# A change to a kernel

A Trainium2 kernel in raw Bass. Each change is traced through the code before it is run; then its result is given, and at the end why.

## The inputs

From the reference program:

~~~python
kernel_name = 'mk_adaln_ffn_d2_seqx_r4_22ac69'
~~~

The reference program's inputs, by name, type and shape:

~~~text
x: float32 [8, 256, 512]
cond_2048: float32 [8, 512]
L0_cond_W_emb: float32 [512, 1024]
L0_cond_b_emb: float32 [1024]
L0_cond_g_norm: float32 [512]
L0_cond_W_qkv: float32 [512, 1536]
L0_cond_g_q: float32 [32]
L0_cond_g_k: float32 [32]
L0_cond_W_out: float32 [512, 512]
L0_ffn_w_up_q: int32 [2048, 512]
L0_ffn_w_up_scale: float32 [2048, 8]
L0_ffn_b_up: float32 [2048]
L0_ffn_w_up_lora_a: float32 [512, 16]
L0_ffn_w_up_lora_b: float32 [16, 2048]
L0_ffn_w_down_q: int32 [512, 2048]
L0_ffn_w_down_scale: float32 [512, 32]
L0_ffn_b_down: float32 [512]
L0_ffn_w_down_lora_a: float32 [2048, 16]
L0_ffn_w_down_lora_b: float32 [16, 512]
L1_cond_coupling: float32 [512, 512]
L1_cond_bias: float32 [512]
L1_ffn_Wr: float32 [512, 8]
L1_ffn_Wg: float32 [8, 512, 352]
L1_ffn_Wu: float32 [8, 512, 352]
L1_ffn_Wd: float32 [8, 352, 512]
L1_ffn_Sg: float32 [512, 1408]
L1_ffn_Su: float32 [512, 1408]
L1_ffn_Sd: float32 [1408, 512]
L1_ffn_Wsg: float32 [512, 1]
~~~

## The kernel

This version passes the check below. Parts that the changes do not touch are left out, as marked.

~~~python
import concourse.bass as bass
from concourse import mybir
from contextlib import ExitStack
F32, F16, BF16, I32 = mybir.dt.float32, mybir.dt.float16, mybir.dt.bfloat16, mybir.dt.int32
ALU = mybir.AluOpType
ACT = mybir.ActivationFunctionType
AX = mybir.AxisListType
P = 128
B, T, N = 8, 256, 512
NC = N // P
HEADS, DH = 16, 32
HPC = P // DH
H0 = 2048
HC = H0 // P
QBLOCK = 64
R = 16
PIECE = 1024
PIECES = 2 * NC * H0 // PIECE
DT, EPSILON, ALPHA, BETA, CLAMP = 0.01, 0.08, 0.7, 0.8, 20.0
def layer0(nc, dram, xs):
    ctx = ExitStack()
    with ctx:
        sb = lambda n, s, d=F32: ctx.enter_context(nc.sbuf_tensor(n, s, d))
        sem = lambda n: ctx.enter_context(nc.semaphore(n))
        w_emb = sb("w_emb", [P, NC, 2 * N])
        early = w_emb[:].rearrange("p c n -> p (c n)")
        qk = early[:, 0:2 * NC * T].rearrange("p (c a t) -> p c a t", a=2, t=T)
        pr = early[:, 2048:3072].rearrange("p (u a t) -> p u a t", u=2, a=2)
        prT = early[:, 3072:4096].rearrange("p (u a t) -> p u a t", u=2, a=2)
# ... lines 30 to 54 left out
        rs = sb("rs", [P, 2, T])
        nmax = sb("nmax", [P, 2, 2])
        psum_e = sb("psum_e", [P, HEADS, 2])
        rinv = sb("rinv", [P, HEADS, 2])
        late = sb("late", [P, 3 * NC * T])
        o = late[:, 0:1024].rearrange("p (a n) -> p a n", a=2)
        oT = late[:, 1024:2048].rearrange("p (c t) -> p c t", c=NC)
        x1 = late[:, 2048:3072].rearrange("p (c t) -> p c t", c=NC)
        lora_up, lora_dn = late[0:R, 0:N + H0], late[32:32 + R, 0:N + H0]
        bank = [ctx.enter_context(nc.psum_tensor(f"l0bank{i}", [P, 512], F32)) for i in range(8)]
        G, Rb, Ob, D = bank[0:2], bank[2:4], bank[4:6], bank[6:8]
        names = ("x_in xs_in emb_in qkv_in codes0 codes1 lora vec_in eye mm_ss mm_lora a_sqx a_rstd a_sq a_hr a_v a_exp a_up "
                 "p_nrm p_qk p_hr p_v p_s p_t p_pv p_ot p_wo p_up p_dn d_xn d_qk d_max d_pt d_o d_ot d_x1 d_x2 chain achain amps gch wo_in stage scaled").split()
        S = {n: sem("l0_" + n) for n in names}
        block = ctx.enter_context(nc.Block())
        xv = xs[:, 0:NC * B * T].rearrange("p (c b t) -> p c b t", c=NC, b=B)
        codes_in = [S["codes0"], S["codes1"]]
        RELUS = HC // 2
        def ffn_schedule():
            heads, n = [], 4
            for h in range(HEADS):
                k = 2 if h < 12 else 1
                heads.append(list(range(n, n + k)))
                n += k
            assert n == 2 * HC
            return [0, 1], [2, 3], heads
        ffn_first, ffn_second, ffn_heads = ffn_schedule()
        @block.sync
        def _(sp):
            sp.dma_start(vecs[:, 0:62], dram["vecs"]).then_inc(S["vec_in"], 16)
            sp.dma_start(b_dn[:], dram["b_dn"]).then_inc(S["vec_in"], 16)
            sp.dma_start(b_scan[:], dram["b_scan"]).then_inc(S["vec_in"], 16)
            sp.dma_start(w_emb[:], dram["w_emb"]).then_inc(S["emb_in"], 16)
            for half, factors in enumerate((lora_up, lora_dn)):
                sp.dma_start(factors, dram["lora"][half]).then_inc(S["lora"], 16)
            for h in range(PIECES):
                u = h % 2
                if h >= 2:
                    sp.wait_ge(S["stage"], h - 1)
                if h < PIECES // 2:
                    cols = slice(h % 2 * PIECE, h % 2 * PIECE + PIECE)
                    sp.dma_start(codes[u], dram["up_q"][:, h // 2, cols]).then_inc(codes_in[u], 16)
                    for half in range(2):
                        sp.dma_start(scales[u][half * 64:half * 64 + 64, :],
                                     dram["up_s"][2 * (h // 2) + half, cols].partition_broadcast(64)).then_inc(codes_in[u], 16)
                else:
                    hc = 2 * (h - PIECES // 2)
                    sp.dma_start(codes[u], dram["dn_q"][:, hc:hc + 2, :].rearrange("p a n -> p (a n)")).then_inc(codes_in[u], 16)
                    for a in range(2):
                        for half in range(2):
                            sp.dma_start(scales[u][half * 64:half * 64 + 64, a * N:(a + 1) * N],
                                         dram["dn_s"][2 * (hc + a) + half].partition_broadcast(64)).then_inc(codes_in[u], 16)
                if h == 3:
                    sp.dma_start(w_out[:], dram["w_out"]).then_inc(S["wo_in"], 16)
        @block.gpsimd
        def _(pl):
            pl.memset(ones[:], 1.0).then_inc(S["gch"], 1)
            pl.memset(ident[:], 0.0).then_inc(S["gch"], 1)
            pl.memset(headones[:], 1.0).then_inc(S["gch"], 1)
            pl.memset(eps, 1e-6).then_inc(S["gch"], 1)
            pl.wait_ge(S["gch"], 4)
            pl.affine_select(out=ident[:], in_=ident[:], compare_op=ALU.not_equal, fill=1.0, base=0,
                             pattern=[[-1, P]], channel_multiplier=1).then_inc(S["gch"], 1)
            hv = headones[:].rearrange("p (h d) -> p h d", d=DH)
            pl.affine_select(out=hv, in_=hv, compare_op=ALU.is_ge, fill=0.0, base=0,
                             pattern=[[-DH, HPC], [0, DH]], channel_multiplier=1).then_inc(S["gch"], 1)
            pl.wait_ge(S["gch"], 6)
            pl.affine_select(out=hv, in_=hv, compare_op=ALU.is_ge, fill=0.0, base=DH - 1,
                             pattern=[[DH, HPC], [0, DH]], channel_multiplier=-1).then_inc(S["eye"], 1)
        @block.scalar
        def _(act):
            act.dma_start(xv[:, :, 0, :], dram["x"][:, :, 0, :]).then_inc(S["x_in"], 16)
            act.dma_start(w_qkv[:], dram["w_qkv"]).then_inc(S["qkv_in"], 16)
            act.dma_start(xv[:, :, 1:, :], dram["x"][:, :, 1:, :]).then_inc(S["xs_in"], 16)
            act.wait_ge(S["eye"], 1)
            act.wait_ge(S["vec_in"], 48)
            act.wait_ge(S["x_in"], 16)
            nc.scalar.preload_act_table_set("natural_log_exp_and_others")
            def relu(n, j):
                act.wait_ge(S["p_up"], n * RELUS + j + 1)
                for i in range(2):
                    ins = act.activation(hid[:, 2 * j + i, :], D[j % 2][:, i * T:(i + 1) * T], ACT.Relu, bias=b_up[:, 2 * j + i:2 * j + i + 1])
                ins.then_inc(S["a_up"], 1)
            def batch(b, ffn):
                act.activation(sq[:], xv[:, :, bass.ds(b, 1), :].rearrange("p c o t -> p c (o t)"), ACT.Square).then_inc(S["a_sqx"], 1)
                act.wait_ge(S["p_nrm"], b + 1)
                act.activation(rs[:, 0, :], Rb[0][:, 0:T], ACT.Ln, scale=1.0 / N, bias=eps).then_inc(S["achain"], 1)
                act.wait_ge(S["achain"], b * 5 + 1)
                act.activation(rs[:, 1, :], rs[:, 0, :], ACT.Exp, scale=-0.5).then_inc(S["a_rstd"], 1)
                def square(c):
                    act.wait_ge(S["p_qk"], b * NC + c + 1)
                    act.activation(sqh[:, c % 2], G[c % 2][:].rearrange("p (a t) -> p a t", a=2), ACT.Square).then_inc(S["a_sq"], 1)
                square(0)
                for c in range(NC):
                    if c + 1 < NC:
                        square(c + 1)
                    act.wait_ge(S["p_hr"], b * NC + c + 1)
                    act.activation(rh[:, c % 2], Rb[c % 2][:].rearrange("p (a t) -> p a t", a=2), ACT.Ln, scale=1.0 / DH, bias=eps).then_inc(S["achain"], 1)
                    act.wait_ge(S["achain"], b * 5 + 2 + c)
                    act.activation(rh[:, c % 2], rh[:, c % 2], ACT.Exp, scale=-0.5).then_inc(S["a_hr"], 1)
                for i in range(2):
                    act.wait_ge(S["p_v"], b * 2 + i + 1)
                    act.activation(v[:, i, :], Ob[i][:], ACT.Copy).then_inc(S["a_v"], 1)
                if ffn:
                    relu(b - 1, 0)
                    relu(b - 1, 1)
                for h in range(HEADS):
                    if ffn and h:
                        for part in ffn_heads[h - 1]:
                            if part < HC and part % 2:
                                relu(b - 1, part // 2)
                    act.wait_ge(S["d_max"], b * HEADS + h + 1)
                    for qc in range(2):
                        ins = act.activation(pr[:, h % 2, qc, :], G[h % 2][:, qc * T:(qc + 1) * T], ACT.Exp,
                                             bias=nmax[:, h % 2, qc:qc + 1], accum_out=psum_e[:, h, qc:qc + 1])
                    ins.then_inc(S["a_exp"], 1)
            batch(0, False)
            act.wait_ge(S["xs_in"], 16)
            with act.Fori(1, B) as b:
                batch(b, True)
            for j in range(RELUS):
                relu(B - 1, j)
# ... lines 177 to 317 left out
        def _(dve):
            count = [0]
            def link(ins, at=None):
                count[0] += 1
                ins.then_inc(S["chain"], 1)
                dve.wait_ge(S["chain"], count[0] if at is None else at + count[0])
# ... lines 324 to 329 left out
            dve.scalar_tensor_tensor(g_q, g_q, DH ** -0.5, g_k, ALU.mult, ALU.mult).then_inc(S["amps"], 1)
            base = count[0]
            KD = 2
# ... lines 333 to 336 left out
                dve.scalar_tensor_tensor(scales[u], codes[u], 7.5, scales[u], ALU.subtract, ALU.mult).then_inc(S["scaled"], 1)
# ... lines 338 to 346 left out
            def second(n, i):
                dve.wait_ge(S["p_dn"], n * 2 + i + 1)
                for c in (2 * i, 2 * i + 1):
                    slot = xv[:, c, bass.ds(n, 1), :].rearrange("p o t -> p (o t)")
                    ins = dve.scalar_tensor_tensor(slot, D[i][:, (c % 2) * T:(c % 2 + 1) * T], bias2[:, c:c + 1], slot, ALU.add, ALU.add)
                ins.then_inc(S["d_x2"], 1)
            def batch(b, ffn):
                count[0] = 0
                at = base + b * KD
                xb = xv[:, :, bass.ds(b, 1), :].rearrange("p c o t -> p c (o t)")
                dve.wait_ge(S["a_rstd"], b + 1)
                link(dve.tensor_tensor(xn[:], xb, rs[:, 1:2, :].to_broadcast([P, NC, T]), ALU.mult), at)
                for c in range(NC):
                    ins = dve.tensor_scalar(xn[:, c, :], xn[:, c, :], amp[:, c, bass.ds(b, 1)], ss[:, NC + c, bass.ds(b, 1)], ALU.mult, ALU.add)
                ins.then_inc(S["d_xn"], 1)
                for c in range(NC):
                    dve.wait_ge(S["a_hr"], b * NC + c + 1)
                    dve.scalar_tensor_tensor(qk[:, c, 0, :], G[c % 2][:, 0:T], g_q, rh[:, c % 2, 0, :], ALU.mult, ALU.mult)
                    dve.tensor_tensor(qk[:, c, 1, :], G[c % 2][:, T:2 * T], rh[:, c % 2, 1, :], ALU.mult).then_inc(S["d_qk"], 1)
                def row_max(h):
                    dve.wait_ge(S["p_s"], b * HEADS + h + 1)
                    dve.tensor_reduce(nmax[:, h % 2, :], G[h % 2][:].rearrange("p (a t) -> p a t", a=2), AX.X, ALU.max, negate=True).then_inc(S["d_max"], 1)
                row_max(0)
                for h in range(HEADS):
                    if h + 1 < HEADS:
                        if h >= 1:
                            dve.wait_ge(S["a_exp"], b * HEADS + h)
                        row_max(h + 1)
                    dve.wait_ge(S["p_t"], b * HEADS + h + 1)
                    dve.tensor_copy(prT[:, h % 2].rearrange("p a t -> p (a t)"), Rb[h % 2][:]).then_inc(S["d_pt"], 1)
                    if not ffn:
                        restore(h)
                    elif h == HEADS - 2:
                        second(b - 1, 0)
                dve.wait_ge(S["a_exp"], (b + 1) * HEADS)
                link(dve.reciprocal(rinv[:], psum_e[:]), at)
                dve.wait_ge(S["p_pv"], b + 1)
                for qc in range(2):
                    ins = dve.tensor_tensor(o[:, qc, :].rearrange("p (h d) -> p h d", d=DH), Ob[qc][:].rearrange("p (h d) -> p h d", d=DH),
                                            rinv[:, :, qc:qc + 1].to_broadcast([P, HEADS, DH]), ALU.mult)
                ins.then_inc(S["d_o"], 1)
                if ffn:
                    second(b - 1, 1)
                for i in range(2):
                    dve.wait_ge(S["p_ot"], b * 2 + i + 1)
                    dve.tensor_copy(oT[:, 2 * i:2 * i + 2, :].rearrange("p a t -> p (a t)"), D[i][:]).then_inc(S["d_ot"], 1)
                for i in range(2):
                    dve.wait_ge(S["p_wo"], b * 2 + i + 1)
                    if i == 0:
                        dve.wait_ge(S["d_ot"], b * 2 + 2)
                    dve.tensor_tensor(x1[:, 2 * i:2 * i + 2, :].rearrange("p a t -> p (a t)"), G[i][:], oT[:, 2 * i:2 * i + 2, :].rearrange("p a t -> p (a t)"), ALU.add).then_inc(S["d_x1"], 1)
                assert count[0] == KD
            batch(0, False)
            with dve.Fori(1, B) as b:
                batch(b, True)
            for i in range(2):
                second(B - 1, i)
E1, F1, FS = 8, 352, 1408
LANES = P // E1
TE = F1 // LANES
TS = FS // P
TILES = TE + TS
G = 32
NG = T // G
GT = G * B
W = NC * B
RK = [DT / 2, DT / 2, DT, DT / 6]
SHIFT = 2.0 ** 13
def linear_terms():
    import numpy as np
    q, p, d, q2, q3, q4 = np.eye(6)
    e = EPSILON * BETA
    p2 = p + DT / 2 * e * (q - p)
    p3 = p + DT / 2 * e * (q2 - p2)
    p4 = p + DT * e * (q3 - p3)
    rows = [q + RK[0] * (d - p / BETA), q + RK[1] * (d - p2 / BETA), q + RK[2] * (d - p3 / BETA),
            (-q + q2 + 2 * q3 + q4) / 3 + RK[3] * (d - p4 / BETA),
            (-p + p2 + 2 * p3 + p4) / 3 + RK[3] * e * (q4 - p4)]
    return np.array(rows)
def layer1(nc, dram, xs, out):
    ctx = ExitStack()
    with ctx:
        sb = lambda n, s, d=F32: ctx.enter_context(nc.sbuf_tensor(n, s, d))
        sem = lambda n: ctx.enter_context(nc.semaphore(n))
        cT = sb("cT", [P, NC, N])
        chi = sb("chi", [P, NC, N], F16)
        clo = sb("clo", [P, NC, N], F16)
        kp = sb("kp", [P, 8])
        b_scan = sb("b_scan1", [P, NC])
# ... lines 436 to 442 left out
        cq, cp, cd = (sb(n, [P, 5, W]) for n in ("coef_q", "coef_p", "coef_d"))
        c2 = sb("coef2", [P, 3, W]); c3 = sb("coef3", [P, 2, W]); c4 = sb("coef4", [P, 2, W])
        A = [sb(f"lin{u}", [P, 5, W]) for u in range(2)]
        md, mp_ = (sb(n, [P, 5, W]) for n in ("from_drive", "from_p"))
        mq = sb("from_q", [P, 4, W])
        ms, ms3, ms4 = (sb(n, [P, r, W]) for n, r in (("from_q2", 3), ("from_q3", 2), ("from_q4", 2)))
        zeros = sb("zeros", [P, 512], BF16)
        trace = sb("trace", [P, NC, G, B])
        qg = sb("qg", [P, NC, GT])
        wgu = sb("wgu", [P, 2, 2, NC, P])
        wd = sb("wd", [P, 2, N])
        wr = sb("wr", [P, NC, E1 + 1])
        ident = sb("ident1", [P, P])
        lanes = sb("lanes", [P, E1])
        rt = sb("rt", [P, 2, E1 + 1]); top = sb("top", [P, 2, 8]); topi = sb("topi", [P, 2, 8], mybir.dt.uint32); topf = sb("topf", [P, 2, 8])
        ex = sb("ex", [P, 2, E1 + 1]); es = sb("es", [P, 2, 4]); msk = sb("msk", [P, 2, 2, E1]); wide = sb("wide", [P, 2, 2, P])
        neg = sb("neg", [P, 2])
        gates = sb("gates", [P, 2, GT])
        sg = sb("sg", [P, GT]); ha = sb("ha", [P, GT]); hb = sb("hb", [P, GT]); hg = sb("hg", [P, 2, GT])
        oo = sb("oo", [P, NC, G, B])
        pscan = ctx.enter_context(nc.psum_tensor("pscan", [P, NC, 2, B], F32))
        pg = ctx.enter_context(nc.psum_tensor("pg", [P, 512], F32))
        pu = ctx.enter_context(nc.psum_tensor("pu", [P, 512], F32))
        pd = [ctx.enter_context(nc.psum_tensor(f"pd{i}", [P, 512], F32)) for i in range(2)]
        pr_ = ctx.enter_context(nc.psum_tensor("prouter", [P, 512], F32))
        names = ("cin vin eye par mx kps scale_rdy linit coef th_ready t32_ready sq_ready tl_ready ic_ready q_ready clip_ready pclip_ready e_ready "
                 "traced lin_ready copied dchain pchain wg0 wg1 wd0 wd1 up_done dn_done gate_done sg_ready ha_ready hb_ready hid_ready fin out_ready stored "
                 "spseq plseq dveseq rt_mm rt_max rt_exp rt_wide rt_tr gates_ready rchain rachain").split()
        S = {n: sem("l1_" + n) for n in names}
        wsem = [S["wg0"], S["wg1"]]; dsem = [S["wd0"], S["wd1"]]
        block = ctx.enter_context(nc.Block())
        v3 = lambda ap: ap.rearrange("p (c b) -> p c b", b=B)
        xv = xs[:, 0:NC * B * T].rearrange("p (c b t) -> p c b t", c=NC, b=B)
        def drive(t):
            return xs[:, bass.ds(t, NC * B * T)].rearrange("p (c b t) -> p c b t", c=NC, b=B)[:, :, :, 0]
        coefs = linear_terms()
        def walk(eng, before, step, after):
            with eng.Fori(0, G // 2) as i:
                for u in range(2):
                    step(None, i, u, 2 * i + u, True, False)
            with eng.Fori(0, NG - 1) as seg:
                before(seg)
                for u in range(2):
                    step(seg, 0, u, G + seg * G + u, True, True)
                with eng.Fori(1, G // 2) as i:
                    for u in range(2):
                        step(seg, i, u, G + seg * G + 2 * i + u, True, True)
                after(seg)
            before(NG - 1)
            for u in range(2):
                step(NG - 1, 0, u, None, False, True)
            with eng.Fori(1, G // 2) as i:
                for u in range(2):
                    step(NG - 1, i, u, None, False, True)
            after(NG - 1)
        def is_first(i, u):
            return isinstance(i, int) and i == 0 and u == 0
        def gate_row(i, u):
            return (i * 3) // 32 if u else (i * 3 - 3) // 32
        @block.sync
        def _(sp):
            sp.dma_start(cT[:], dram["coupling"]).then_inc(S["cin"], 16)
            sp.dma_start(b_scan[:], dram["b_scan"]).then_inc(S["vin"], 16)
            sp.dma_start(wr[:], dram["w_router"]).then_inc(S["vin"], 16)
            sp.dma_start(state[0][:], dram["cond"]).then_inc(S["vin"], 16)
            sp.dma_start(qraw[:], dram["cond"]).then_inc(S["vin"], 16)
            def load(tile, slot, done):
                sp.wait_ge(S["up_done"], done)
                sp.sem_inc(S["spseq"], 1)
                sp.dma_start(wgu[:, slot].rearrange("p a c f -> p (a c f)"),
                             dram["w_tiles"][bass.ds(tile, 1), :, 0:2 * N].rearrange("o p n -> (o p) n")).then_inc(wsem[slot], 16)
                sp.wait_ge(S["dn_done"], done)
                sp.sem_inc(S["spseq"], 1)
                sp.dma_start(wd[:, slot, :],
                             dram["w_tiles"][bass.ds(tile, 1), :, 2 * N:3 * N].rearrange("o p n -> (o p) n")).then_inc(dsem[slot], 16)
            with sp.Fori(0, NG) as seg:
                done = seg * TILES + 2
                load(0, 0, done)
                load(1, 1, done - 1)
                with sp.Fori(1, G // 2) as i:
                    for u in range(2):
                        load(2 * i + u, u, done + 2 * i + u - 1)
                load(TILES - 1, 0, done + TILES - 2)
                sp.wait_ge(S["out_ready"], seg * NC + NC + 1)
                sp.sem_inc(S["spseq"], 1)
                sp.dma_start(out[:, :, bass.ds(seg * G, G), :], oo[:]).then_inc(S["stored"], 16)
            sp.wait_ge(S["stored"], 16 * (NG + 1))
        @block.gpsimd
        def _(pl):
# ... lines 532 to 551 left out
            K = 7
            def next_linear(t, u, k, at, pclips):
                dv = drive(t).unsqueeze(1).to_broadcast([P, 5, NC, B])
                pl.tensor_tensor(md[:].rearrange("p r (c b) -> p r c b", b=B), dv, cd[:].rearrange("p r (c b) -> p r c b", b=B), ALU.mult).then_inc(S["pchain"], 1)
                pl.wait_ge(S["pclip_ready"], pclips)
                pl.tensor_tensor(mp_[:], rows(pst[:], 5), cp[:], ALU.mult).then_inc(S["pchain"], 1)
                pl.wait_ge(S["pchain"], at + k + 2)
                pl.tensor_tensor(A[u][:], md[:], mp_[:], ALU.add).then_inc(S["lin_ready"], 1)
                pl.wait_ge(S["lin_ready"], t + 1)
                pl.sem_inc(S["plseq"], 1)
            next_linear(0, 0, 0, 0, 1)
            def step(seg, i, u, t, scan, tile):
# ... lines 564 to 567 left out
                pl.tensor_tensor(mq[:], rows(state[0][:], 4), cq[:, 1:5, :], ALU.mult).then_inc(S["pchain"], 1)
# ... lines 569 to 571 left out
                pl.tensor_tensor(ms[:], rows(state[1][:], 3), c2[:], ALU.mult).then_inc(S["pchain"], 1)
                pl.wait_ge(S["e_ready"], t * 3 + 1)
                pl.sem_inc(S["plseq"], 1)
                pl.wait_ge(S["pchain"], at + 2)
                pl.tensor_tensor(A[u][:, 2:5, :], A[u][:, 2:5, :], ms[:], ALU.add).then_inc(S["e_ready"], 1)
                pl.wait_ge(S["q_ready"], t * 4 + 3)
                pl.tensor_tensor(ms3[:], rows(state[2][:], 2), c3[:], ALU.mult).then_inc(S["pchain"], 1)
                pl.wait_ge(S["e_ready"], t * 3 + 2)
                pl.sem_inc(S["plseq"], 1)
                pl.wait_ge(S["pchain"], at + 3)
                pl.tensor_tensor(A[u][:, 3:5, :], A[u][:, 3:5, :], ms3[:], ALU.add).then_inc(S["pchain"], 1)
                pl.wait_ge(S["q_ready"], t * 4 + 4)
                pl.sem_inc(S["plseq"], 1)
                pl.wait_ge(S["pchain"], at + 4)
                pl.tensor_tensor(ms4[:], rows(state[3][:], 2), c4[:], ALU.mult).then_inc(S["pchain"], 1)
                pl.wait_ge(S["pchain"], at + 5)
                pl.tensor_tensor(A[u][:, 3:5, :], A[u][:, 3:5, :], ms4[:], ALU.add).then_inc(S["e_ready"], 1)
                pl.wait_ge(S["e_ready"], t * 3 + 3)
                pl.sem_inc(S["plseq"], 1)
# ... lines 591 to 593 left out
        def _(act):
            act.wait_ge(S["scale_rdy"], 1)
            nc.scalar.preload_act_table_set("exp_and_others")
            def step(seg, i, u, t, scan, tile):
                for s in range(4):
                    if scan:
                        src = qraw if s == 0 else state[s]
                        act.wait_ge(S["q_ready"], t * 4 + s + 1)
                        act.activation(th[:, :, 0, :], v3(src[:]), ACT.Tanh).then_inc(S["th_ready"], 1)
                        act.activation(t32[:], src[:], ACT.Tanh).then_inc(S["t32_ready"], 1)
                        if s == 0:
                            act.wait_ge(S["clip_ready"], t + 1)
                        act.activation(sq[:], state[s][:], ACT.Square).then_inc(S["sq_ready"], 1)
                    if tile and s == 2:
                        silu(seg * TILES + 2 * i + u)
            def silu(n):
                act.wait_ge(S["gate_done"], n + 1)
                act.activation(sg[:], pg[:, 0:GT], ACT.Tanh, scale=0.5).then_inc(S["sg_ready"], 1)
            def before(seg):
                act.wait_ge(S["traced"], seg * G + G)
                act.wait_ge(S["up_done"], seg * TILES + 2)
                act.activation(qg[:], trace[:].rearrange("p c t b -> p c (t b)"), ACT.Copy).then_inc(S["copied"], 1)
                act.wait_ge(S["rt_max"], seg + 1)
                for c in range(2):
                    act.activation(ex[:, c, 0:E1], rt[:, c, 0:E1], ACT.Exp, bias=neg[:, c:c + 1], accum_out=es[:, c, 0:1])
                    ins = act.activation(ex[:, c, E1:E1 + 1], rt[:, c, E1:E1 + 1], ACT.Exp, scale=-1.0)
                ins.then_inc(S["rt_exp"], 1)
            walk(act, before, step, lambda seg: silu(seg * TILES + TILES - 1))
        @block.tensor
        def _(pe):
            mm = nc.tensor.matmul
            pe.wait_ge(S["eye"], 2)
            pe.wait_ge(S["vin"], 64)
            pe.wait_ge(S["scale_rdy"], 1)
            pe.wait_ge(S["coef"], 1)
            pe.sem_inc(S["up_done"], 2)
            pe.sem_inc(S["dn_done"], 2)
            def gate(slot, n, ks):
                if 0 in ks:
                    pe.wait_ge(wsem[slot], 16 * loads(slot, n))
                    pe.wait_ge(S["ha_ready"], n[0] * TILES + n[1] + 1)
                for k in ks:
                    ins = mm(pg[:, 0:GT], wgu[:, slot, 0, k, :], qg[:, k, :], start=(k == 0), stop=(k == NC - 1))
                if NC - 1 in ks:
                    ins.then_inc(S["gate_done"], 1)
            def up(slot, n, ks):
                if 0 in ks:
                    pe.wait_ge(S["hb_ready"], n[0] * TILES + n[1] + 1)
                for k in ks:
                    ins = mm(pu[:, 0:GT], wgu[:, slot, 1, k, :], qg[:, k, :], start=(k == 0), stop=(k == NC - 1))
                if NC - 1 in ks:
                    ins.then_inc(S["up_done"], 1)
            def down(slot, seg, j, dloads, ms_):
                if 0 in ms_:
                    pe.wait_ge(S["hid_ready"], seg * TILES + j + 1)
                    pe.wait_ge(dsem[slot], dloads)
                for m in ms_:
                    ins = mm(pd[m // 2][:, (m % 2) * GT:(m % 2 + 1) * GT], wd[:, slot, m * P:(m + 1) * P], hg[:, slot, :],
                             start=False, stop=False, skip_group_check=True)
                if NC - 1 in ms_:
                    ins.then_inc(S["dn_done"], 1)
            def loads(slot, n):
                seg, i = n[0], n[2]
                return seg * (17 if slot == 0 else 16) + i + 1
            def down_loads(u, seg, i):
                return 16 * (seg * 17 + i + 1) if u else 16 * (seg * 16 + i)
            def step(seg, i, u, t, scan, tile):
                if tile:
                    n = (seg, 2 * i + u, i)
# ... lines 663 to 682 left out
            def before(seg):
                pe.wait_ge(S["copied"], seg + 1)
                for c in range(2):
                    for k in range(NC):
                        ins = mm(pr_[:, 16 * c:16 * c + E1 + 1], qg[:, k, c * P:(c + 1) * P], wr[:, k, :], start=(k == 0), stop=(k == NC - 1))
                ins.then_inc(S["rt_mm"], 1)
                pe.wait_ge(S["out_ready"], seg * NC + 1)
                for i in range(2):
                    mm(pd[i][:], zeros[:, 0:P], zeros[:], start=True, stop=False, skip_group_check=True)
                pe.wait_ge(S["rt_wide"], seg + 1)
                for r in range(2):
                    for c in range(2):
                        ins = nc.tensor.transpose(pr_[:, r * GT + c * P:r * GT + (c + 1) * P], wide[:, c, r, :], ident[:])
                ins.then_inc(S["rt_tr"], 1)
# ... lines 697 to 704 left out
        def _(dve):
            setup = [0]
            def link(ins):
                setup[0] += 1
                ins.then_inc(S["rchain"], 1)
                dve.wait_ge(S["rchain"], setup[0])
            dve.wait_ge(S["cin"], 16)
            dve.tensor_reduce(kp[:, 0:1], cT[:].rearrange("p c n -> p (c n)"), AX.X, ALU.max, apply_absolute_value=True).then_inc(S["mx"], 1)
            dve.wait_ge(S["par"], 1)
            link(dve.tensor_scalar(kp[:, 1:2], kp[:, 1:2], 2.0 ** -100, None, ALU.max))
            ki = kp[:].bitcast(I32)
            link(dve.tensor_scalar(ki[:, 2:3], ki[:, 1:2], 0x7F800000, None, ALU.bitwise_and))
            link(dve.reciprocal(kp[:, 3:4], kp[:, 2:3]))
            link(dve.tensor_scalar(kp[:, 3:4], kp[:, 3:4], SHIFT, None, ALU.mult))
            for s in range(4):
                link(dve.tensor_scalar(kp[:, 4 + s:5 + s], kp[:, 2:3], RK[s] / SHIFT, None, ALU.mult))
            link(dve.tensor_scalar(chi[:], cT[:], kp[:, 3:4], None, ALU.mult))
            link(dve.scalar_tensor_tensor(clo[:], cT[:], kp[:, 3:4], chi[:], ALU.mult, ALU.subtract))
            dve.wait_ge(S["vin"], 64)
            link(dve.tensor_scalar(unshift[:], b_scan[:], -1.0, ALPHA / BETA, ALU.mult, ALU.add))
            dve.tensor_scalar(pst[:], state[0][:], BETA, ALPHA, ALU.mult, ALU.subtract).then_inc(S["pclip_ready"], 1)
            dve.sem_inc(S["scale_rdy"], 1)
            dve.sem_inc(S["q_ready"], 1)
            dve.sem_inc(S["clip_ready"], 1)
            dve.sem_inc(S["ha_ready"], 1)
            dve.sem_inc(S["hb_ready"], 1)
            dve.sem_inc(S["out_ready"], 1)
            dve.sem_inc(S["stored"], 16)
            K = 13
            def step(seg, i, u, t, scan, tile):
                k = [0]
                def chain(ins):
                    k[0] += 1
                    ins.then_inc(S["dchain"], 1)
                    dve.wait_ge(S["dchain"], t * K + k[0])
                for s in range(4):
                    bulk = tile and not is_first(i, u)
                    if bulk and not scan and s < 2:
                        (hidden_up, hidden_gate)[s](seg, 2 * i + u - 1, 1 - u, gate_row(i, u))
                    if scan:
                        nxt = state[s + 1] if s < 3 else qraw
                        dve.wait_ge(S["t32_ready"], t * 4 + s + 1)
                        dve.tensor_tensor(th[:, :, 1, :], v3(t32[:]), th[:, :, 0, :], ALU.subtract).then_inc(S["tl_ready"], 1)
                        dve.wait_ge(S["sq_ready"], t * 4 + s + 1)
                        chain(dve.scalar_tensor_tensor(cub[:], sq[:], -3.0, state[s][:], ALU.add, ALU.mult))
                        if s == 0:
                            chain(dve.scalar_tensor_tensor(base[:], cub[:], -RK[s] / 3, state[0][:], ALU.mult, ALU.add))
                            dve.wait_ge(S["lin_ready"], t + 1)
                            chain(dve.tensor_tensor(base[:], base[:], A[u][:, 0, :], ALU.add))
                            if bulk:
# ... lines 755 to 760 left out
                        if s == 3:
                            dve.tensor_scalar(pst[:], A[u][:, 4, :], BETA * CLAMP - ALPHA, -BETA * CLAMP - ALPHA, ALU.min, ALU.max).then_inc(S["pclip_ready"], 1)
                        dve.wait_ge(S["ic_ready"], t * 4 + s + 1)
                        chain(dve.scalar_tensor_tensor(v3(part[:]), pscan[:, :, 1, :], kp[:, 4 + s:5 + s], v3(base[:]), ALU.mult, ALU.add))
                        dve.scalar_tensor_tensor(v3(nxt[:]), pscan[:, :, 0, :], kp[:, 4 + s:5 + s], v3(part[:]), ALU.mult, ALU.add).then_inc(S["q_ready"], 1)
                        if s == 3:
                            dve.wait_ge(S["q_ready"], t * 4 + 5)
                            dve.tensor_scalar(state[0][:], qraw[:], CLAMP, -CLAMP, ALU.min, ALU.max).then_inc(S["clip_ready"], 1)
                            dve.tensor_scalar(trace[:, :, bass.ds(2 * i + u, 1), :].rearrange("p c o b -> p c (o b)"), v3(qraw[:]), CLAMP, -CLAMP, ALU.min, ALU.max).then_inc(S["traced"], 1)
                    if tile and s == 2:
                        act_gate(seg * TILES + 2 * i + u)
            def act_gate(n):
                dve.wait_ge(S["sg_ready"], n + 1)
                dve.scalar_tensor_tensor(ha[:], sg[:], 1.0, pg[:, 0:GT], ALU.add, ALU.mult).then_inc(S["ha_ready"], 1)
            def hidden_up(seg, j, slot, row):
                n = seg * TILES + j
                dve.wait_ge(S["up_done"], n + 3)
                dve.wait_ge(S["ha_ready"], n + 2)
                dve.tensor_tensor(hb[:], ha[:], pu[:, 0:GT], ALU.mult).then_inc(S["hb_ready"], 1)
            def hidden_gate(seg, j, slot, row):
                n = seg * TILES + j
                dve.wait_ge(S["hb_ready"], n + 2)
                dve.wait_ge(S["dn_done"], n + 2 if isinstance(j, int) and j == 0 else n + 1)
                g = gates[:, bass.ds(row, 1), :].rearrange("p o t -> p (o t)") if not isinstance(row, int) else gates[:, row, :]
                dve.tensor_tensor(hg[:, slot, :], hb[:], g, ALU.mult).then_inc(S["hid_ready"], 1)
            RL = 10
            def before(seg):
                k = [0]
                base_ = setup[0]
                def chain(ins, wait=True):
                    k[0] += 1
                    ins.then_inc(S["rchain"], 1)
                    if wait:
                        dve.wait_ge(S["rchain"], base_ + seg * RL + k[0])
                dve.wait_ge(S["copied"], seg + 1)
                dve.wait_ge(S["rt_mm"], seg + 1)
                chain(dve.tensor_copy(rt[:], pr_[:, 0:32].rearrange("p (c e) -> p c e", c=2)[:, :, 0:E1 + 1]))
                dve.sem_inc(S["dveseq"], 1)
                for c in range(2):
                    ins = dve.max(top[:, c, :], rt[:, c, 0:E1])
                chain(ins)
                dve.sem_inc(S["dveseq"], 1)
                for c in range(2):
                    dve.max_index(topi[:, c, :], top[:, c, :], rt[:, c, 0:E1])
                dve.tensor_scalar(neg[:], top[:, :, 0:1].rearrange("p c o -> p (c o)"), -1.0, None, ALU.mult).then_inc(S["rt_max"], 1)
                dve.wait_ge(S["rt_max"], seg + 1)
                chain(dve.tensor_copy(topf[:], topi[:]))
                for c in range(2):
                    ins = dve.tensor_scalar(msk[:, c, 0, :], lanes[:], topf[:, c, 0:1], None, ALU.is_equal)
                chain(ins)
                for c in range(2):
                    ins = dve.scalar_tensor_tensor(msk[:, c, 1, :], lanes[:], topf[:, c, 1:2], msk[:, c, 0, :], ALU.is_equal, ALU.add)
                chain(ins)
                dve.wait_ge(S["rt_exp"], seg + 1)
                chain(dve.tensor_scalar(es[:, :, 1:2], es[:, :, 0:1], 2.0, None, ALU.mult), False)
                chain(dve.tensor_scalar(es[:, :, 2:3], ex[:, :, E1:E1 + 1], 1.0, 2.0, ALU.add, ALU.mult))
                chain(dve.reciprocal(es[:, :, 1:3], es[:, :, 1:3]))
                for c in range(2):
                    ins = dve.scalar_tensor_tensor(msk[:, c, 0, :], msk[:, c, 1, :], es[:, c, 1:2], ex[:, c, 0:E1], ALU.mult, ALU.mult)
                chain(ins)
                for c in range(2):
                    dve.tensor_copy(wide[:, c, 0, :].rearrange("p (e r) -> p e r", r=LANES), msk[:, c, 0, :].unsqueeze(2).to_broadcast([P, E1, LANES]))
                    ins = dve.tensor_copy(wide[:, c, 1, :], es[:, c, 2:3].to_broadcast([P, P]))
                ins.then_inc(S["rt_wide"], 1)
                dve.wait_ge(S["rt_tr"], seg + 1)
                chain(dve.tensor_copy(gates[:].rearrange("p a t -> p (a t)"), pr_[:]))
                dve.sem_inc(S["dveseq"], 1)
                assert k[0] == RL, k
            def after(seg):
                hidden_up(seg, TILES - 2, 1, 1)
                hidden_gate(seg, TILES - 2, 1, 1)
                act_gate(seg * TILES + TILES - 1)
                hidden_up(seg, TILES - 1, 0, 1)
                hidden_gate(seg, TILES - 1, 0, 1)
                dve.wait_ge(S["dn_done"], seg * TILES + TILES + 2)
                dve.wait_ge(S["stored"], 16 * seg + 16)
                for c in range(NC):
                    dve.scalar_tensor_tensor(oo[:, c], pd[c // 2][:, (c % 2) * GT:(c % 2 + 1) * GT].rearrange("p (t b) -> p t b", b=B), unshift[:, c:c + 1],
                                             xv[:, c, :, bass.ds(seg * G, G)].rearrange("p b t -> p t b"), ALU.add, ALU.add).then_inc(S["out_ready"], 1)
            walk(dve, before, step, after)
def build(nc, dram, out):
    with nc.sbuf_tensor("xs", [P, NC * B * T + T], F32) as xs:
        layer0(nc, dram, xs)
        layer1(nc, dram, xs, out)
def arranged(inputs, np):
    g = lambda n: np.asarray(inputs[n])
    rows = lambda a: a.reshape(a.shape[0] // P, P, *a.shape[1:])
    part = lambda a: np.moveaxis(rows(a), 0, 1)
    up_q, dn_q = g("L0_ffn_w_up_q").T, g("L0_ffn_w_down_q").T
    a = {
        "x": np.ascontiguousarray(part(g("x").transpose(2, 0, 1))),
        "w_emb": part(g("L0_cond_W_emb")), "w_qkv": part(g("L0_cond_W_qkv")), "w_out": part(g("L0_cond_W_out")),
        "up_q": part(up_q), "dn_q": part(dn_q), "up_s": g("L0_ffn_w_up_scale").T, "dn_s": g("L0_ffn_w_down_scale").T,
        "lora": np.stack([np.concatenate([g("L0_ffn_w_up_lora_a").T, g("L0_ffn_w_up_lora_b")], 1),
                          np.concatenate([g("L0_ffn_w_down_lora_a").T, g("L0_ffn_w_down_lora_b")], 1)]),
        "vecs": np.concatenate([part(g("cond_2048").T).reshape(P, NC * B), part(g("L0_cond_b_emb")), part(g("L0_cond_g_norm")),
                                part(g("L0_ffn_b_up")), np.tile(g("L0_cond_g_q"), HPC)[:, None], np.tile(g("L0_cond_g_k"), HPC)[:, None]], 1),
        "b_dn": part(g("L0_ffn_b_down")), "b_scan": part(g("L1_cond_bias")),
    }
    def columns(e, s):
        mixed = g(e).reshape(E1, N, TE, LANES).transpose(2, 1, 0, 3).reshape(TE, NC, P, P)
        shared = g(s).reshape(NC, P, TS, P).transpose(2, 0, 1, 3)
        return np.concatenate([mixed, shared], 0).transpose(0, 2, 1, 3).reshape(TILES, P, N)
    down = np.concatenate([g("L1_ffn_Wd").reshape(E1, TE, LANES, N).transpose(1, 0, 2, 3).reshape(TE, P, N), g("L1_ffn_Sd").reshape(TS, P, N)], 0)
    a["w_tiles"] = np.concatenate([columns("L1_ffn_Wg", "L1_ffn_Sg"), columns("L1_ffn_Wu", "L1_ffn_Su"), down], 2)
    a["coupling"] = part(g("L1_cond_coupling").T)
    a["cond"] = part(g("cond_2048").T).reshape(P, W)
    a["w_router"] = part(np.concatenate([g("L1_ffn_Wr"), g("L1_ffn_Wsg")], 1))
    return {k: np.ascontiguousarray(v) for k, v in a.items()}
def kernel(**inputs):
# ... lines 871 to 875 left out
    arrays, dram = {}, {}
    for name, a in arranged(inputs, _np).items():
        arrays[f"in_{name}"] = a
        dram[name] = nc.dram_tensor(f"in_{name}", a.shape, _mybir.dt.from_np(a.dtype), kind="ExternalInput").ap()
    out = nc.dram_tensor("out", (P, NC, T, B), _mybir.dt.float32, kind="ExternalOutput").ap()
# ... lines 881 to 884 left out
~~~

## The check

Each version is built for the chip and then run in the instruction-level simulator with its race detector on. The run must end, and the outputs must be finite and agree with the reference within bounds. A version can fail by a data race, a semaphore race, a deadlock, NaN or inf, wrong values, a read of memory that it has not written, or a refusal by the build. The simulator fills memory that was never written with NaN and refuses most reads of bytes that still belong to an earlier tile. The race detector takes semaphore waits and drains, with what follows from them, as order. Queue order serves between TensorE's matmuls and transposes, except in the row-tile case below; on another engine it does not order a compute instruction's write after an earlier compute instruction's read, whatever the distance. It also counts as data races, when nothing orders them, two engines on one PSUM bank and 32-partition quadrant, reads included; two matmuls from different row tiles of one tiling mode into one bank and quadrant; and two Pool instructions in which different Q7 cores both read or both write the same 16 partitions, the cores being counted from each operand's start partition. A wait on an engine's compute instruction covers its earlier compute instructions. Most reads of SBUF or PSUM bytes last written under another tensor's name are refused, padding included.

## Change 1, to the kernel above

~~~diff
--- before.py
+++ after.py
@@ -6,6 +6,12 @@
 ACT = mybir.ActivationFunctionType
 AX = mybir.AxisListType
 P = 128
+E1, F1, FS = 8, 352, 1408
+LANES = P // E1
+TE = F1 // LANES
+TS = FS // P
+TILES = TE + TS
+Q_BITS = 8
 B, T, N = 8, 256, 512
 NC = N // P
 HEADS, DH = 16, 32
@@ -17,7 +23,7 @@
 PIECE = 1024
 PIECES = 2 * NC * H0 // PIECE
 DT, EPSILON, ALPHA, BETA, CLAMP = 0.01, 0.08, 0.7, 0.8, 20.0
-def layer0(nc, dram, xs):
+def layer0(nc, dram, xs, wk, w_split):
     ctx = ExitStack()
     with ctx:
         sb = lambda n, s, d=F32: ctx.enter_context(nc.sbuf_tensor(n, s, d))
@@ -61,14 +67,17 @@
         oT = late[:, 1024:2048].rearrange("p (c t) -> p c t", c=NC)
         x1 = late[:, 2048:3072].rearrange("p (c t) -> p c t", c=NC)
         lora_up, lora_dn = late[0:R, 0:N + H0], late[32:32 + R, 0:N + H0]
+        half_in = [sb(f"half_in{a}", [P, N]) for a in range(2)]
+        half_out = [sb(f"half_out{a}", [P, 2, N], F16) for a in range(2)]
         bank = [ctx.enter_context(nc.psum_tensor(f"l0bank{i}", [P, 512], F32)) for i in range(8)]
         G, Rb, Ob, D = bank[0:2], bank[2:4], bank[4:6], bank[6:8]
         names = ("x_in xs_in emb_in qkv_in codes0 codes1 lora vec_in eye mm_ss mm_lora a_sqx a_rstd a_sq a_hr a_v a_exp a_up "
-                 "p_nrm p_qk p_hr p_v p_s p_t p_pv p_ot p_wo p_up p_dn d_xn d_qk d_max d_pt d_o d_ot d_x1 d_x2 chain achain amps gch wo_in stage scaled").split()
+                 "p_nrm p_qk p_hr p_v p_s p_t p_pv p_ot p_wo p_up p_dn d_xn d_qk d_max d_pt d_o d_ot d_x1 d_x2 chain achain amps gch wo_in stage scaled half_in0 half_in1 half_out0 half_out1 half_read half_split gmax seq plseq plmul summed").split()
         S = {n: sem("l0_" + n) for n in names}
         block = ctx.enter_context(nc.Block())
         xv = xs[:, 0:NC * B * T].rearrange("p (c b t) -> p c b t", c=NC, b=B)
         codes_in = [S["codes0"], S["codes1"]]
+        half_loaded, half_stored = [S["half_in0"], S["half_in1"]], [S["half_out0"], S["half_out1"]]
         RELUS = HC // 2
         def ffn_schedule():
             heads, n = [], 4
@@ -106,8 +115,28 @@
                                          dram["dn_s"][2 * (hc + a) + half].partition_broadcast(64)).then_inc(codes_in[u], 16)
                 if h == 3:
                     sp.dma_start(w_out[:], dram["w_out"]).then_inc(S["wo_in"], 16)
+            def load_half(tile, a, reads):
+                sp.wait_ge(S["half_read"], reads)
+                sp.sem_inc(S["seq"], 1)
+                sp.dma_start(half_in[a][:], dram["w_tiles"][bass.ds(tile, 1), :, a * N:(a + 1) * N].rearrange("o p n -> (o p) n")).then_inc(half_loaded[a], 16)
+            with sp.Fori(0, TILES) as tile:
+                for a in range(2):
+                    load_half(tile, a, 2 * tile + a + 1)
+            with sp.Fori(0, TILES) as tile:
+                for a in range(2):
+                    load_half(tile, a, 2 * TILES + 2 * tile + a + 1)
+                for a in range(2):
+                    sp.wait_ge(S["half_split"], 2 * tile + a + 1)
+                    sp.sem_inc(S["seq"], 1)
+                    sp.dma_start(w_split[bass.ds(tile, 1), :, a * 2 * N:(a + 1) * 2 * N].rearrange("o p n -> (o p) n"),
+                                 half_out[a][:].rearrange("p h n -> p (h n)")).then_inc(half_stored[a], 16)
+            for a in range(2):
+                sp.wait_ge(half_stored[a], 16 * TILES + 16)
         @block.gpsimd
         def _(pl):
+            pl.sem_inc(S["half_read"], 2)
+            for a in range(2):
+                pl.sem_inc(half_stored[a], 16)
             pl.memset(ones[:], 1.0).then_inc(S["gch"], 1)
             pl.memset(ident[:], 0.0).then_inc(S["gch"], 1)
             pl.memset(headones[:], 1.0).then_inc(S["gch"], 1)
@@ -121,6 +150,48 @@
             pl.wait_ge(S["gch"], 6)
             pl.affine_select(out=hv, in_=hv, compare_op=ALU.is_ge, fill=0.0, base=DH - 1,
                              pattern=[[DH, HPC], [0, DH]], channel_multiplier=-1).then_inc(S["eye"], 1)
+            bound, size = half_out[0][:].rearrange("p h n -> p (h n)").bitcast(F32), half_out[1][:].rearrange("p h n -> p (h n)").bitcast(F32)
+            pl.memset(bound, 0.0).then_inc(S["summed"], 1)
+            with pl.Fori(0, TILES) as tile:
+                for a in range(2):
+                    n = 2 * tile + a
+                    pl.wait_ge(half_loaded[a], 16 * tile + 16)
+                    pl.wait_ge(S["summed"], n + 1)
+                    pl.sem_inc(S["plseq"], 1)
+                    pl.tensor_scalar(size.bitcast(I32), half_in[a][:].bitcast(I32), 0x7FFFFFFF, None, ALU.bitwise_and).then_inc(S["half_read"], 1)
+                    pl.wait_ge(S["half_read"], n + 3)
+                    pl.tensor_tensor(bound, bound, size, ALU.add).then_inc(S["summed"], 1)
+            pl.wait_ge(S["summed"], 2 * TILES + 1)
+            steps = [0]
+            def link(ins):
+                steps[0] += 1
+                ins.then_inc(S["gmax"], 1)
+                pl.wait_ge(S["gmax"], steps[0])
+            width = N // 2
+            while width >= 1:
+                one, other = bound[:, 0:width], bound[:, width:2 * width]
+                link(pl.tensor_tensor(one, one, other, ALU.subtract))
+                link(pl.tensor_scalar(one, one, 0.0, None, ALU.max))
+                link(pl.tensor_tensor(one, one, other, ALU.add))
+                width //= 2
+            link(pl.tensor_copy(wk[:, 2:3], bound[:, 0:1]))
+            link(pl.partition_all_reduce(wk[:, 2:3], wk[:, 2:3], P, bass.bass_isa.ReduceOp.max))
+            link(pl.tensor_scalar(wk[:, 2:3], wk[:, 2:3], 2.0 ** -100, None, ALU.max))
+            ki = wk[:].bitcast(I32)
+            link(pl.tensor_scalar(ki[:, 2:3], ki[:, 2:3], 0x7F800000, None, ALU.bitwise_and))
+            link(pl.tensor_scalar(ki[:, 0:1], ki[:, 2:3], -1.0, float((254 + 13) << 23), ALU.mult, ALU.add))
+            link(pl.tensor_scalar(ki[:, 1:2], ki[:, 2:3], float((13 + Q_BITS) << 23), None, ALU.subtract))
+            with pl.Fori(0, TILES) as tile:
+                for a in range(2):
+                    pl.wait_ge(half_loaded[a], 16 * (TILES + tile) + 16)
+                    pl.wait_ge(half_stored[a], 16 * tile + 16)
+                    pl.sem_inc(S["plseq"], 1)
+                    pl.tensor_scalar(half_out[a][:, 0, :], half_in[a][:], wk[:, 0:1], None, ALU.mult)
+                    pl.tensor_scalar(half_in[a][:], half_in[a][:], wk[:, 0:1], None, ALU.mult).then_inc(S["plmul"], 1)
+                    pl.wait_ge(S["plmul"], 2 * tile + a + 1)
+                    pl.tensor_tensor(half_out[a][:, 1, :], half_in[a][:], half_out[a][:, 0, :], ALU.subtract).then_inc(S["half_split"], 1)
+                    pl.wait_ge(S["half_split"], 2 * tile + a + 1)
+                    pl.sem_inc(S["half_read"], 1)
         @block.scalar
         def _(act):
             act.dma_start(xv[:, :, 0, :], dram["x"][:, :, 0, :]).then_inc(S["x_in"], 16)
@@ -401,11 +472,6 @@
                 batch(b, True)
             for i in range(2):
                 second(B - 1, i)
-E1, F1, FS = 8, 352, 1408
-LANES = P // E1
-TE = F1 // LANES
-TS = FS // P
-TILES = TE + TS
 G = 32
 NG = T // G
 GT = G * B
@@ -423,7 +489,7 @@
             (-q + q2 + 2 * q3 + q4) / 3 + RK[3] * (d - p4 / BETA),
             (-p + p2 + 2 * p3 + p4) / 3 + RK[3] * e * (q4 - p4)]
     return np.array(rows)
-def layer1(nc, dram, xs, out):
+def layer1(nc, dram, xs, wk, w_split, out):
     ctx = ExitStack()
     with ctx:
         sb = lambda n, s, d=F32: ctx.enter_context(nc.sbuf_tensor(n, s, d))
@@ -449,7 +515,8 @@
         zeros = sb("zeros", [P, 512], BF16)
         trace = sb("trace", [P, NC, G, B])
         qg = sb("qg", [P, NC, GT])
-        wgu = sb("wgu", [P, 2, 2, NC, P])
+        qh = sb("qh", [P, 2, NC, GT], F16)
+        wgu = sb("wgu", [P, 2, 2, 2, NC, P], F16)
         wd = sb("wd", [P, 2, N])
         wr = sb("wr", [P, NC, E1 + 1])
         ident = sb("ident1", [P, P])
@@ -466,7 +533,7 @@
         pd = [ctx.enter_context(nc.psum_tensor(f"pd{i}", [P, 512], F32)) for i in range(2)]
         pr_ = ctx.enter_context(nc.psum_tensor("prouter", [P, 512], F32))
         names = ("cin vin eye par mx kps scale_rdy linit coef th_ready t32_ready sq_ready tl_ready ic_ready q_ready clip_ready pclip_ready e_ready "
-                 "traced lin_ready copied dchain pchain wg0 wg1 wd0 wd1 up_done dn_done gate_done sg_ready ha_ready hb_ready hid_ready fin out_ready stored "
+                 "traced lin_ready copied q_high q_low dchain pchain wg0 wg1 wd0 wd1 up_done dn_done gate_done sg_ready ha_ready hb_ready hid_ready fin out_ready stored "
                  "spseq plseq dveseq rt_mm rt_max rt_exp rt_wide rt_tr gates_ready rchain rachain").split()
         S = {n: sem("l1_" + n) for n in names}
         wsem = [S["wg0"], S["wg1"]]; dsem = [S["wd0"], S["wd1"]]
@@ -509,8 +576,8 @@
             def load(tile, slot, done):
                 sp.wait_ge(S["up_done"], done)
                 sp.sem_inc(S["spseq"], 1)
-                sp.dma_start(wgu[:, slot].rearrange("p a c f -> p (a c f)"),
-                             dram["w_tiles"][bass.ds(tile, 1), :, 0:2 * N].rearrange("o p n -> (o p) n")).then_inc(wsem[slot], 16)
+                sp.dma_start(wgu[:, slot].rearrange("p a h c f -> p (a h c f)"),
+                             w_split[bass.ds(tile, 1), :, :].rearrange("o p n -> (o p) n")).then_inc(wsem[slot], 16)
                 sp.wait_ge(S["dn_done"], done)
                 sp.sem_inc(S["spseq"], 1)
                 sp.dma_start(wd[:, slot, :],
@@ -608,10 +675,11 @@
                         silu(seg * TILES + 2 * i + u)
             def silu(n):
                 act.wait_ge(S["gate_done"], n + 1)
-                act.activation(sg[:], pg[:, 0:GT], ACT.Tanh, scale=0.5).then_inc(S["sg_ready"], 1)
+                act.activation(sg[:], pg[:, 0:GT], ACT.Tanh, scale=wk[:, 3:4]).then_inc(S["sg_ready"], 1)
             def before(seg):
                 act.wait_ge(S["traced"], seg * G + G)
                 act.wait_ge(S["up_done"], seg * TILES + 2)
+                act.activation(qh[:, 0], trace[:].rearrange("p c t b -> p c (t b)"), ACT.Copy, scale=2.0 ** Q_BITS).then_inc(S["q_high"], 1)
                 act.activation(qg[:], trace[:].rearrange("p c t b -> p c (t b)"), ACT.Copy).then_inc(S["copied"], 1)
                 act.wait_ge(S["rt_max"], seg + 1)
                 for c in range(2):
@@ -628,19 +696,24 @@
             pe.wait_ge(S["coef"], 1)
             pe.sem_inc(S["up_done"], 2)
             pe.sem_inc(S["dn_done"], 2)
+            def split_product(dst, slot, a, ks):
+                for k in ks:
+                    for w, q in ((0, 0), (0, 1), (1, 0)):
+                        ins = mm(dst[:, 0:GT], wgu[:, slot, a, w, k, :], qh[:, q, k, :],
+                                 start=(k == 0 and w == q), stop=(k == NC - 1 and w == 1))
+                return ins
             def gate(slot, n, ks):
                 if 0 in ks:
                     pe.wait_ge(wsem[slot], 16 * loads(slot, n))
                     pe.wait_ge(S["ha_ready"], n[0] * TILES + n[1] + 1)
-                for k in ks:
-                    ins = mm(pg[:, 0:GT], wgu[:, slot, 0, k, :], qg[:, k, :], start=(k == 0), stop=(k == NC - 1))
+                    pe.wait_ge(S["q_low"], n[0] + 1)
+                ins = split_product(pg, slot, 0, ks)
                 if NC - 1 in ks:
                     ins.then_inc(S["gate_done"], 1)
             def up(slot, n, ks):
                 if 0 in ks:
                     pe.wait_ge(S["hb_ready"], n[0] * TILES + n[1] + 1)
-                for k in ks:
-                    ins = mm(pu[:, 0:GT], wgu[:, slot, 1, k, :], qg[:, k, :], start=(k == 0), stop=(k == NC - 1))
+                ins = split_product(pu, slot, 1, ks)
                 if NC - 1 in ks:
                     ins.then_inc(S["up_done"], 1)
             def down(slot, seg, j, dloads, ms_):
@@ -723,6 +796,7 @@
             dve.wait_ge(S["vin"], 64)
             link(dve.tensor_scalar(unshift[:], b_scan[:], -1.0, ALPHA / BETA, ALU.mult, ALU.add))
             dve.tensor_scalar(pst[:], state[0][:], BETA, ALPHA, ALU.mult, ALU.subtract).then_inc(S["pclip_ready"], 1)
+            link(dve.tensor_scalar(wk[:, 3:4], wk[:, 1:2], 0.5, None, ALU.mult))
             dve.sem_inc(S["scale_rdy"], 1)
             dve.sem_inc(S["q_ready"], 1)
             dve.sem_inc(S["clip_ready"], 1)
@@ -776,13 +850,13 @@
                 n = seg * TILES + j
                 dve.wait_ge(S["up_done"], n + 3)
                 dve.wait_ge(S["ha_ready"], n + 2)
-                dve.tensor_tensor(hb[:], ha[:], pu[:, 0:GT], ALU.mult).then_inc(S["hb_ready"], 1)
+                dve.scalar_tensor_tensor(hb[:], pu[:, 0:GT], wk[:, 1:2], ha[:], ALU.mult, ALU.mult).then_inc(S["hb_ready"], 1)
             def hidden_gate(seg, j, slot, row):
                 n = seg * TILES + j
                 dve.wait_ge(S["hb_ready"], n + 2)
                 dve.wait_ge(S["dn_done"], n + 2 if isinstance(j, int) and j == 0 else n + 1)
                 g = gates[:, bass.ds(row, 1), :].rearrange("p o t -> p (o t)") if not isinstance(row, int) else gates[:, row, :]
-                dve.tensor_tensor(hg[:, slot, :], hb[:], g, ALU.mult).then_inc(S["hid_ready"], 1)
+                dve.scalar_tensor_tensor(hg[:, slot, :], hb[:], wk[:, 1:2], g, ALU.mult, ALU.mult).then_inc(S["hid_ready"], 1)
             RL = 10
             def before(seg):
                 k = [0]
@@ -792,6 +866,9 @@
                     ins.then_inc(S["rchain"], 1)
                     if wait:
                         dve.wait_ge(S["rchain"], base_ + seg * RL + k[0])
+                dve.wait_ge(S["q_high"], seg + 1)
+                dve.wait_ge(S["up_done"], seg * TILES + 2)
+                dve.scalar_tensor_tensor(qh[:, 1], trace[:].rearrange("p c t b -> p c (t b)"), 2.0 ** Q_BITS, qh[:, 0], ALU.mult, ALU.subtract).then_inc(S["q_low"], 1)
                 dve.wait_ge(S["copied"], seg + 1)
                 dve.wait_ge(S["rt_mm"], seg + 1)
                 chain(dve.tensor_copy(rt[:], pr_[:, 0:32].rearrange("p (c e) -> p c e", c=2)[:, :, 0:E1 + 1]))
@@ -839,9 +916,10 @@
                                              xv[:, c, :, bass.ds(seg * G, G)].rearrange("p b t -> p t b"), ALU.add, ALU.add).then_inc(S["out_ready"], 1)
             walk(dve, before, step, after)
 def build(nc, dram, out):
-    with nc.sbuf_tensor("xs", [P, NC * B * T + T], F32) as xs:
-        layer0(nc, dram, xs)
-        layer1(nc, dram, xs, out)
+    w_split = nc.dram_tensor("w_split", (TILES, P, 4 * N), F16, kind="Internal").ap()
+    with nc.sbuf_tensor("xs", [P, NC * B * T + T], F32) as xs, nc.sbuf_tensor("wk", [P, 4], F32) as wk:
+        layer0(nc, dram, xs, wk, w_split)
+        layer1(nc, dram, xs, wk, w_split, out)
 def arranged(inputs, np):
     g = lambda n: np.asarray(inputs[n])
     rows = lambda a: a.reshape(a.shape[0] // P, P, *a.shape[1:])
~~~

### Trace

1. Hunks in order.
 - E1, F1, FS, LANES=16, TE=22, TS=11, TILES=33 move up; `Q_BITS = 8` is new.
 - `layer0` takes `wk` and `w_split`. It gains `half_in[0..1]` ([P,512] F32) and `half_out[0..1]` ([P,2,512] F16), plus semaphores half_in0/1, half_out0/1, half_read, half_split, gmax, seq, plseq, plmul, summed.
 - SP: two 33-trip loops load halves of `w_tiles`; the second also stores `half_out` to `w_split`.
 - Pool: a sum of absolute values, a fold and partition reduction into `wk` columns 0..2, then a scale-and-split loop.
 - `layer1`: `qh` F16 is new and `wgu` becomes F16 with a high/low axis; q_high and q_low are added; loads read `w_split`.
 - ACT: `silu` scale becomes `wk[:, 3:4]`; `qh[:, 0]` is written.
 - PE: three products per k into `pg` and `pu`.
 - DVE: `wk[:, 3:4]` is written, `hb` and `hg` take `wk[:, 1:2]`, and `qh[:, 1]` is written.
 - `build`: allocates `w_split` (Internal) and `wk`.

2. Sizes. `half_in` adds 2×2048 = 4096 bytes per partition and `half_out` 2×(2×512×2) = 4096. `wgu` was 2·2·4·128·4 = 8192 bytes and is now 2·2·2·4·128·2 = 8192. `qh` adds 2·4·256·2 = 4096. Some allocations are unprinted, so the total cannot be formed. The bitcast of `half_out[a]` to F32 gives 1024/2 = 512 columns, matching `half_in`.

3. First SP/Pool loop. `pl.sem_inc(S["half_read"], 2)` opens SP's waits for 1 and 2. Trip tile=0, a=0: `half_loaded[0]` ≥ 16, `summed` ≥ 1 from the memset, AND into `size`, half_read becomes 3, wait n+3 = 3, add, summed becomes 2. Tile=16, a=1 (n=33): summed ≥ 34, half_read reaches 36. Last, n=65: half_read reaches 68, summed 67 against `2 * TILES + 1` = 67. Can SP overwrite `half_in[0]` early? Its tile=1 load waits for 3, which is exactly the read at n=0. Only one DMA per half_loaded semaphore is in flight, because the next load needs the read that itself followed the full count.

4. Fold. Each of `one`/`other` at widths 256..1 computes max(one−other,0)+other, every instruction followed by a wait on `gmax`. `bound` holds sums of magnitudes, at least as large as each magnitude, so the maximum bounds all weights up to rounding.

5. Exponent arithmetic. With e the biased exponent, column 0 becomes (267−e)<<23, the value 2^(13−(e−127)). Column 1 becomes (e−21)<<23, the value 2^((e−127)−21). VectorE-style fp32 arithmetic would be exact, since every term is a small integer times 2^23. The floor 2^-100 gives e ≥ 27, so 267−e ≤ 240 fits a positive int32. Scaled weights stay below 2^14, and `qh` at most 20·256 = 5120, both inside fp16. Is each operation legal on Pool? `partition_all_reduce` is cross-partition work fit for GpSimd. On an int32 `bitwise_and` there the Trainium skill does not say; nothing printed refuses it.

6. Second loop counts. SP tile=0 waits half_read ≥ 67 and 68; the value is 68. Pool waits `half_loaded[a]` ≥ 16·33+16 = 544, the 34th load, and `half_stored[a]` ≥ 16, preset. After the split, `half_split` = 1 and half_read = 69; SP's tile=1, a=0 load waits for 66+2+0+1 = 69. SP stores wait for half_split 1 and 2. Pool at tile=1 needs half_stored 32, the store issued before the tile=1 load. Last trip: loads wait for 131 and 132, and stores bring half_stored to 16+528 = 544, equal to `16 * TILES + 16`. No cycle appears, and the stores have landed before the layer ends.

7. Same loop, instruction by instruction, Pool on Pool. First: `pl.tensor_scalar(half_out[a][:, 0, :], half_in[a][:], wk[:, 0:1], None, ALU.mult)` reads all of `half_in[a]` and carries no increment. Next: `pl.tensor_scalar(half_in[a][:], half_in[a][:], wk[:, 0:1], None, ALU.mult).then_inc(S["plmul"], 1)` writes all of `half_in[a]`. Does any wait stand between them? None: the wait on `plmul` comes after the second. The waits before the first concern the load and the store. This is a write after an earlier read on the Pool queue, ordered by queue position only. The check states that queue order on an engine other than TensorE does not order that pair. It occurs at tile=0, a=0 and on all 66 trips.

8. Could the core split excuse it? Both instructions start at partition 0 with 128 partitions, so each core meets its own 16 partitions in both, and on the chip each core would go through them in turn. That helps the values, but by the stated rule queue order on Pool does not order a write after an earlier read, whatever the distance. The finding of step 7 stands: nothing but queue position orders the pair.

9. The rest of that loop. The subtract reads `half_in` and `half_out[a][:,0]`; the wait on plmul covers both producers. SP's store waits half_split, covering both halves of `half_out`. The next load waits half_read, incremented after the half_split wait. These close.

10. `qh`. ACT writes `qh[:, 0]` after traced and up_done ≥ seg·33+2, so every prior gate and up product is complete. DVE's read of `qh[:, 0]` in the earlier segment precedes the later traced increments. DVE waits q_high, then writes `qh[:, 1]`, then signals q_low; PE's gate waits q_low ≥ seg+1, and up follows gate on the queue. DVE's later rewrites of `trace` come after `rchain` waits that cover its earlier read. ACT's read of `trace` for `qh` precedes `copied`, which DVE awaits.

11. PE. Order (0,0),(0,1),(1,0): start is true only for k=0 with (0,0), since (1,1) is absent; stop is at k=3 with (1,0). Both operands are F16, with layout a,h,c,f matching the stored columns a·1024 + h·512. One accumulation group per bank at a time.

12. Scales. `pg` holds gate/wk1; `sg` = tanh(0.5·wk1·pg) is right. `ha` keeps one factor, `hb` removes the one from `pu`, and `hg` removes the one from `pg`. `wk[:, 3:4]` is written before `scale_rdy`, which ACT awaits; the added `link` enters `setup[0]`, which `base_` reads later. Values would match.

13. Weighing. Counts, arithmetic, `qh` hand-offs and DRAM order hold. The one fault is the in-place scaling of `half_in[a]` right behind an unawaited Pool read of the same bytes, present on every schedule from tile 0, before layer 1 begins. Legality of Pool's integer AND is the remaining doubt and is weaker. The forecast is a data race reported on `half_in`.

Verdict before the run: it fails with a data race (chance of passing: 12 in 100).

### Result

The version was refused by the build.

~~~text
AssertionError: tensor_scalar on nc.gpsimd: op0=bitwise_and and op1=bypass must each be one of bypass, add, subtract, mult, max, min, is_equal, is_gt, is_ge, is_le, is_lt, the Pool engine's TENSOR_SCALAR op set (neuron-cc: NCC_IXCG966 "Instruction engine check failed (Pool)"; a bit-vector op pair is a Vector-engine-only form there, NCC_IBIR766). not_equal and the bit-vector ops run on nc.vector.tensor_scalar; divide, pow, mod and abs_max on neither engine's tensor_scalar
  line 959, in kernel: build(nc, dram, out)
  line 921, in build: layer0(nc, dram, xs, wk, w_split)
  line 135, in layer0: @block.gpsimd
  line 161, in _: pl.tensor_scalar(size.bitcast(I32), half_in[a][:].bitcast(I32), 0x7FFFFFFF, None, ALU.bitwise_and).then_inc(S["half_read"], 1)
~~~

## Trying a fix

The build stops at `pl.tensor_scalar(size.bitcast(I32), ...)`: the Pool engine's TENSOR_SCALAR set holds add, subtract, mult, max, min and comparisons, and no bit operation. Change 1 brought that line in, and `link(pl.tensor_scalar(ki[:, 2:3], ki[:, 2:3], 0x7F800000, None, ALU.bitwise_and))` would be refused next. This repair supplies a magnitude and a leading power of two by Pool arithmetic. Moving them to VectorE would weave 66 trips into its batch program. The magnitude is 2·max(x, 0) − x. For positive fp32 x, q = x·(2^23 + 1), rounded, less q·(1 − 2^-24), rounded, is the power of two at or below x, with mantissa bits zero. Separately, step 7's write to `half_in[a]` behind its reader is unawaited, so a counted wait is added there.

~~~diff
--- before.py
+++ after.py
@@ -157,10 +157,12 @@
                     n = 2 * tile + a
                     pl.wait_ge(half_loaded[a], 16 * tile + 16)
-                    pl.wait_ge(S["summed"], n + 1)
+                    pl.wait_ge(S["summed"], 4 * tile + 2 * a + 1)
                     pl.sem_inc(S["plseq"], 1)
-                    pl.tensor_scalar(size.bitcast(I32), half_in[a][:].bitcast(I32), 0x7FFFFFFF, None, ALU.bitwise_and).then_inc(S["half_read"], 1)
+                    pl.tensor_scalar(size, half_in[a][:], 0.0, 2.0, ALU.max, ALU.mult).then_inc(S["summed"], 1)
+                    pl.wait_ge(S["summed"], 4 * tile + 2 * a + 2)
+                    pl.tensor_tensor(size, size, half_in[a][:], ALU.subtract).then_inc(S["half_read"], 1)
                     pl.wait_ge(S["half_read"], n + 3)
                     pl.tensor_tensor(bound, bound, size, ALU.add).then_inc(S["summed"], 1)
-            pl.wait_ge(S["summed"], 2 * TILES + 1)
+            pl.wait_ge(S["summed"], 4 * TILES + 1)
             steps = [0]
             def link(ins):
@@ -179,5 +181,7 @@
             link(pl.tensor_scalar(wk[:, 2:3], wk[:, 2:3], 2.0 ** -100, None, ALU.max))
             ki = wk[:].bitcast(I32)
-            link(pl.tensor_scalar(ki[:, 2:3], ki[:, 2:3], 0x7F800000, None, ALU.bitwise_and))
+            link(pl.tensor_scalar(wk[:, 3:4], wk[:, 2:3], 2.0 ** 23 + 1.0, None, ALU.mult))
+            link(pl.tensor_scalar(wk[:, 1:2], wk[:, 3:4], 1.0 - 2.0 ** -24, None, ALU.mult))
+            link(pl.tensor_tensor(wk[:, 2:3], wk[:, 3:4], wk[:, 1:2], ALU.subtract))
             link(pl.tensor_scalar(ki[:, 0:1], ki[:, 2:3], -1.0, float((254 + 13) << 23), ALU.mult, ALU.add))
             link(pl.tensor_scalar(ki[:, 1:2], ki[:, 2:3], float((13 + Q_BITS) << 23), None, ALU.subtract))
@@ -187,7 +191,8 @@
                     pl.wait_ge(half_stored[a], 16 * tile + 16)
                     pl.sem_inc(S["plseq"], 1)
-                    pl.tensor_scalar(half_out[a][:, 0, :], half_in[a][:], wk[:, 0:1], None, ALU.mult)
+                    pl.tensor_scalar(half_out[a][:, 0, :], half_in[a][:], wk[:, 0:1], None, ALU.mult).then_inc(S["plmul"], 1)
+                    pl.wait_ge(S["plmul"], 4 * tile + 2 * a + 1)
                     pl.tensor_scalar(half_in[a][:], half_in[a][:], wk[:, 0:1], None, ALU.mult).then_inc(S["plmul"], 1)
-                    pl.wait_ge(S["plmul"], 2 * tile + a + 1)
+                    pl.wait_ge(S["plmul"], 4 * tile + 2 * a + 2)
                     pl.tensor_tensor(half_out[a][:, 1, :], half_in[a][:], half_out[a][:, 0, :], ALU.subtract).then_inc(S["half_split"], 1)
                     pl.wait_ge(S["half_split"], 2 * tile + a + 1)
~~~

No bit operation is left on Pool. `summed` rises twice a trip and ends at 1 + 132 = `4 * TILES + 1`; `plmul` ends at 132; `half_read` keeps its counts. The scratch columns 1 and 3 of `wk` are rewritten later, and no memory is added. The refusal came early, so a later one may be hidden: Pool's int32 exponent lines, the partition reduction, or the space total. These weigh more than the new counts. Chance of passing: 60 in 100.

The patched version passed the check.

The pass confirms that the arithmetic forms of the magnitude and the power of two build and keep the values within bounds; the patched version was not run on a chip. The patch cures the fault. It spends one more Pool instruction and one more wait on each magnitude, two more instructions on the power of two, and a wait between the two scalings of `half_in[a]`. That the pair without the last of these waits is unordered follows from the check's stated rule and not from a report. No other Pool bit operation is printed.

## Why change 1 failed

The rule comes from the build's message: on Pool, both ops of a `tensor_scalar` have to lie in a fixed set of arithmetic and comparison ops, and the bit-vector ops run on `nc.vector.tensor_scalar`. Before the change, the printed exponent masking stood in layer 1 on `dve`, where that form is allowed, and Pool had no part in scaling the weights.

On a chip. The build refuses this version, so no program exists and nothing reaches a chip.

The trace in hindsight. Step 5 went wrong. It asked whether `bitwise_and` is legal on Pool and closed with "nothing printed refuses it", which rests on the absence of a rule. Step 13 then ranked that doubt below the race. The printed code offered a warning: the passing kernel does its masking with `0x7F800000` in a `dve.tensor_scalar`, and the change writes the same masking for `wk` on `pl`. A build refusal comes before any race report.

Steps 7 and 8 apply the check's rule on a write after an earlier read to the unawaited pair on `half_in[a]`, and nothing but queue position orders that pair. Step 13 went wrong in calling the pair "the one fault" and in forecasting a race report, as did the verdict: the failing version never reached the detector. The semaphore counts in steps 3 and 6 recount correctly.

To carry over. When a `tensor_scalar` is written for Pool, check both of its ALU ops against Pool's own set, in which the message allows no bit-vector op, even where the kernel uses the same form on `dve`. Settle that before ranking races, because the build refuses first.
